# A change to a kernel

A Trainium2 kernel in raw Bass. Each change is traced through the code before it is run; then its result is given, and at the end why.

## The inputs

The reference program's inputs, by name, type and shape:

~~~text
x: float32 [6250, 96]
src: int32 [200000]
dst: int32 [200000]
edge_attr_96: float32 [200000, 96]
L0_gnn_W: float32 [96, 96]
L0_gnn_att_src: float32 [96]
L0_gnn_att_dst: float32 [96]
L0_gnn_bias: float32 [96]
L1_gnn_W_pre: float32 [96, 96]
L1_gnn_b_pre: float32 [96]
L1_gnn_W1: float32 [96, 96]
L1_gnn_b1: float32 [96]
L1_gnn_W2: float32 [96, 96]
L1_gnn_b2: float32 [96]
~~~

## The kernel

This version passes the check below. Parts that the changes do not touch are left out, as marked.

~~~python
from contextlib import ExitStack
import concourse.bass as bass
from concourse import mybir
FP32 = mybir.dt.float32
INT32 = mybir.dt.int32
INT16 = mybir.dt.int16
BF16 = mybir.dt.bfloat16
ALU = mybir.AluOpType
ACT = mybir.ActivationFunctionType
AX = mybir.AxisListType
P = 128
TILES = 8
SLOTS = 5
RING = 3
WIN = 72
SLIM = 40
# ... lines 17 to 22 left out
BOOKED = 5
PART = 7
ROW3, ROW3_PITCH = 214, 216
HOTS = 2
LAST_ROWS = (128, 128, 64)
def gnn(nc, x, src, dst, edge_attr, w0, att_src, att_dst, bias0, w_pre, b_pre, w1, b1, w2, b2, out):
    N, D = x.shape
    E = src.shape[0]
    GE = P * TILES
    GROUPS = -(-E // GE)
    ROUNDS = (GROUPS - 1) // SLOTS
    LAST = GROUPS - 1
    LAST_E = E - LAST * GE
    LAST_T = next(t for t in range(1, TILES + 1) if LAST_E % t == 0 and LAST_E // t <= P)
    assert LAST == ROUNDS * SLOTS and LAST_T == TILES // 2
    D1 = D + 1
    D2 = D + 2
# ... lines 40 to 44 left out
    NP = CHUNKS * CN
    assert NP >= N + WIN
    SLIM_G = SLIM_ROUNDS * SLOTS
    TG = GROUPS - SLIM_G
# ... lines 49 to 52 left out
    MN = MB * P
# ... lines 54 to 63 left out
    MAXW = -(-(N - 1) // SLIM)
    BITS = N.bit_length()
    ctx = ExitStack()
    with ctx:
# ... lines 68 to 73 left out
        table0 = nc.dram_tensor("table0", (N, D2), FP32, kind="Internal").ap()
        table1 = nc.dram_tensor("table1", (N, D), FP32, kind="Internal").ap()
        fetch_src = nc.dram_tensor("fetch_src", (ROUNDS, BOOKED * P), INT32, kind="Internal").ap()
        iota = sb("iota", [P, NP], mybir.dt.int16)
        node = sb("node", [P, 2 * NP])
        adst, peak = node[:, 0:NP], node[:, NP:2 * NP]
        acc = sb("acc", [D1, NP])
        x1 = sb("x1", [P, NP // P, D2])
# ... lines 82 to 84 left out
        rows = sb("rows", [P, SLOTS, TILES * D2])
# ... lines 86 to 97 left out
        onehot_x = sb("onehot_x", [P, TILES * WIN])
# ... lines 99 to 117 left out
        hot = sb("hot", [P, HOTS, PART, 3 * ROW3], BF16)
        zcol = hot[:, :, :, :].rearrange("p s i e -> p (s i e)").bitcast(FP32)[:, 0:RING * CN]\
            .rearrange("p (r n) -> p r n", r=RING)
        rows_next = hot[:, :, :, :].rearrange("p s i e -> p (s i e)").bitcast(FP32)[:, 0:SLOTS * TILES * D2]\
# ... lines 122 to 138 left out
        steps_i = sb("steps_i", [TG, 2, MAXW], INT32)
        more = sb("more", [TG, 2, MAXW])
        extra = sb("extra", [TG, 2])
        line = sb("line", [1, 2, GROUPS])
        upto = sb("upto", [1, GROUPS])
        run = sb("run", [1, GROUPS])
        win_tab = sb("win_tab", [1, 3, GROUPS + 1], INT32)
        group_no = sb("group_no", [TG, 2], INT32)
        chunk_end = sb("chunk_end", [TG, MCHUNKS], INT32)
        begun = sb("begun", [TG, MCHUNKS, 2])
        begun_col = sb("begun_col", [2 * MCHUNKS, 1])
        since = sb("since", [1, MCHUNKS])
        ready = onehot[0:1, :, :].rearrange("p s n -> p (s n)")[:, 0:ROUNDS * MCHUNKS]\
            .rearrange("p (r c) -> p r c", c=MCHUNKS)
        ready_n = sb("ready_n", [1, ROUNDS + 2])
        due_tab = sb("due_tab", [1, ROUNDS + 1], INT32)
        NB = FULL + 1
        ERA = 8
        PIECE = [NB * c // ERA for c in range(ERA + 1)]
        HC = 3 * ROW3
        assert max(b - a for a, b in zip(PIECE, PIECE[1:])) <= PART and ERA % HOTS == 0 and HC >= BOOKED * P
        key_i = sb("key_i", [P, NB], INT32)
        key = sb("key", [P, NB])
        at_tab = NB * D
        at_src = at_tab + NB * 3 * D // 2
        at_src16 = at_src + HC
        at_got = at_src16 + 3 * ROW3_PITCH // 2
        assert at_got + BOOKED * D <= 2 * NP
# ... lines 167 to 173 stand in the diff
                for i in range(8)]
        AT_LINES, AT_WINDOWS, AT_DUE, AT_SCORE = 5, 6, 8, 10
        assert AT_SCORE < CHUNKS - 1
        parts = [(0, 1), (1, 2), (2, 4), (4, 6), (6, 8), (8, CHUNKS - 1)]
        s_x = sems("s_x", len(parts) + 1)
        s_w0 = sem("s_w0")
        s_last = sem("s_last")
        s_w = sem("s_w")
        s_dsts = sem("s_dsts")
        s_const = sem("s_const")
        s_fill = sem("s_fill")
        s_prep = sem("s_prep")
        s_prepc = sem("s_prepc")
        s_line = sem("s_line")
        s_begun = sem("s_begun")
        s_since = sem("s_since")
        s_tab0 = sem("s_tab0")
        s_tab = sem("s_tab")
        s_mark = sem("s_mark")
# ... lines 193 to 226 left out
        class Edge:
            def __init__(self, n):
# ... lines 229 to 232 left out
                self.free = sem(f"e{n}_free")
                self.pad = sem(f"e{n}_pad")
                self.acc = sem(f"e{n}_acc")
# ... lines 236 to 258 left out
        g_src16 = sem("g_src16")
# ... lines 260 to 262 left out
        e0, e1 = Edge(0), Edge(1)
        t0, tx = Top("t0"), Top("tx")
        x0_acc, x1_acc = sem("x0_acc"), sem("x1_acc")
# ... lines 266 to 269 left out
        e1_hot, e1_msg, x1_hot = sem("e1_hot"), sem("e1_msg"), sem("x1_hot")
        e1_fed = sem("e1_fed")
        g_picked, PICKED = s_w0, 16 * 4
        assert BOOKED == SLOTS
# ... lines 274 to 280 left out
        p_line = bank[7][0:1, 0:2 * GROUPS]
        p_begun = bank[7][0:2 * MCHUNKS, 2 * GROUPS:2 * GROUPS + TG]
        p_since = bank[7][0:1, 0:2 * MCHUNKS]
        p_acc1, px_acc1 = bank[6][0:D, MN:MN + WIN], bank[6][0:D, 0:WIN]
# ... lines 285 to 294 left out
        def tiles_of(g):
            return LAST_T if g is LAST else TILES
# ... lines 297 to 306 left out
        def columns(c):
            return bass.ds(c * CN, CN)
        def first(it):
            return isinstance(it, int) and it == 0
# ... lines 311 to 318 left out
        def groups(eng, body, after_round=None, alone=0):
# ... lines 320 to 326 left out
            with eng.Fori(alone, SLIM_ROUNDS - 1) as it:
                one(it, SLIM, SLIM)
            one(SLIM_ROUNDS - 1, SLIM, WIN)
            with eng.Fori(SLIM_ROUNDS, ROUNDS - 1) as it:
                one(it, WIN, WIN)
            one(ROUNDS - 1, WIN, WIN)
            return body(LAST, ROUNDS, 0, (WIN,))
        def named(it, u, ws):
            return f"{u}_{ws[0]}_{isinstance(it, int)}_{it is ROUNDS}_{first(it)}_{second(it)}"
        due_regs = {}
        def due_chunks(eng, k):
            return eng.value_load(due_tab[0:1, bass.ds(k, 1)], min_val=0, max_val=(MCHUNKS + 1) * DUE)
        def due(eng, k, body, packed=None):
            if packed is None:
                packed = due_chunks(eng, k)
            with eng.If((packed & (DUE - 1)) > 0):
                if eng not in due_regs:
                    due_regs[eng] = eng.alloc_register("due"), eng.alloc_register("chunk")
                n_reg, chunk_reg = due_regs[eng]
                eng.reg_alu(n_reg, packed, DUE - 1, ALU.bitwise_and)
                eng.reg_alu(chunk_reg, packed, DUE.bit_length() - 1, ALU.logical_shift_right)
                with eng.Fori(0, eng.snap(n_reg, min_val=0, max_val=MCHUNKS)):
                    body(eng.snap(chunk_reg, min_val=0, max_val=MCHUNKS - 1))
                    eng.reg_add(chunk_reg, chunk_reg, 1)
        def rest(eng, body, last, packed=None):
            due(eng, ROUNDS, body, packed)
            last(MCHUNKS)
        def cols(half):
            return slice(half[0] * P, half[1] * P)
        def nodes(c, blocks):
            return bass.ds(c * MN, blocks * P)
        def every_chunk(*stages):
            for t in range(-max(lead for lead, _ in stages), CHUNKS):
                for lead, body in stages:
# ... lines 361 to 366 stand in the diff
                at = (it % 2) * SLOTS * TILES + u * TILES
                return flat[:, at:at + TILES]
            at = eng.snap((it & 1) * (SLOTS * TILES) + u * TILES, min_val=0, max_val=(2 * SLOTS - 1) * TILES)
            return flat[:, bass.ds(at, TILES)]
        def rounds(eng, body, alone):
            for it in range(alone):
                body(it, it % 2)
            with eng.Fori(alone // 2, (ROUNDS - 1) // 2) as pair:
                for k in range(2):
                    body(pair * 2 + k, k)
            body(ROUNDS - 1, (ROUNDS - 1) % 2)
        assert (ROUNDS - 1) % 2 == 0 and ROUNDS % 2 == 1
        def of_round(t, it, ahead=0):
            return t[bass.ds((it + ahead) * SLOTS * GE, SLOTS * GE)].rearrange("(u e) -> u e", e=GE)
        def gathered(g, it):
            return 16 * (TILES * it + (len(LAST_ROWS) if g is LAST else TILES))
        def booked(it, u):
            return u < BOOKED and it is not ROUNDS and not first(it)
        def loaded1(it, u):
            return 16 * (it + 1 + (it is ROUNDS))
        def gathered1(it, u):
            if u >= BOOKED:
# ... lines 389 to 415 left out
        def _(sp):
            def indices(u):
                sp.dma_start(src_i[:, 0, u, :], src[u * GE:(u + 1) * GE].rearrange("(p j) -> p j", j=TILES))\
                    .then_inc(e0.src[u], 16)
# ... lines 420 to 434 left out
            round_of(dst_i, dst, 0, 0, e0.dst[0])
            sp.wait_ge(e0.src[0], 16)
            round_of(src_i, src, 1, 1, e0.src[0])
# ... lines 438 to 445 left out
            sp.dma_start(acc[D:D1, :].rearrange("o (a b) -> o a b", b=P), ones[0:NP // P, :]).then_inc(s_w, 16)
            sp.dma_start(src_last[:, 0:2], src[LAST * GE:LAST * GE + 2 * P].rearrange("(p j) -> p j", j=2)).then_inc(s_last, 16)
            sp.dma_start(src_last[0:LAST_E - 2 * P, 2:3], src[LAST * GE + 2 * P:E].rearrange("(p j) -> p j", j=1))\
                .then_inc(s_last, 16)
            def store_table():
                with sp.Fori(0, CHUNKS - 1) as c:
                    sp.wait_ge(a_row, c + 1)
                    sp.dma_start(table0[bass.ds(c * CN, CN), :].rearrange("(b p) d -> p b d", p=P),
                                 x1[:, bass.ds(c * CB, CB), :]).then_inc(a_st, 16)
                sp.wait_ge(a_row, CHUNKS)
                sp.dma_start(table0[(CHUNKS - 1) * CN:N, :], x1[0:LAST_N, (CHUNKS - 1) * CB, :]).then_inc(a_st, 16)
            def last_pieces(to, of, width):
                cut = 2 * P
                for a, b, rows_n, j in ((LAST * GE, LAST * GE + cut, P, 2), (LAST * GE + cut, E, LAST_E - cut, 1)):
                    at = 0 if j == 2 else 2
                    there = to[0:rows_n, at * width:(at + j) * width]
                    if width == 1:
                        yield there, of[a:b].rearrange("(p j) -> p j", j=j)
                    else:
                        yield there, of[a:b, :].rearrange("(p j) d -> p (j d)", j=j)
            def load_last(e):
                sp.dma_start(dst_i[:, 1, 0, :], no_node[:, :]).then_inc(e.pad, 16)
                sp.wait_ge(e.pad, 16)
                for to, of in last_pieces(dst_i[:, 1, 0, :], dst, 1):
# ... lines 470 to 476 stand in the diff
                    sp.wait_ge(e0.dst[0], 16)
                round_of(dst_i, dst, it, 1 - k, e0.dst[0], 1)
                if not first(it):
                    round_of(src_i, src, it, 1 - k, e0.src[0], 1)
                if second(it):
                    pick_fetch_src()
            def pick_fetch_src():
                sp.dma_start(fetch_src.rearrange("r (e j) -> (r e) j", j=1),
                             src[0:ROUNDS * SLOTS * GE].rearrange("(e j) -> e j", j=TILES)[:, TILES - 1:TILES],
                             allow_slow_non_contiguous=True).then_inc(g_picked, 16)
            def load_round1(it, k):
                if first(it):
                    sp.wait_ge(e1.src[0], 16)
# ... lines 490 to 497 stand in the diff
                sp.wait_ge(g_src16, it + 1)
                ahead = 0 if it is ROUNDS - 1 else 1
                sp.dma_start(src_all[:, 0:BOOKED * P],
                             fetch_src[bass.ds(it + ahead, 1), :].broadcast_to([P, BOOKED * P])).then_inc(g_src, 16)
            def store_half(dram, stored):
                sp.dma_start(dram[MCHUNKS * MN:MCHUNKS * MN + HALF * P, :].rearrange("(b p) d -> p b d", p=P),
                             by_block(rowt[:, 0, :])[:, 0:HALF, :]).then_inc(stored, 16)
            def store_end(dram, stored):
                for a, b in ((0, LAST_P), (LAST_P, N - FULL * P)):
                    sp.dma_start(dram[FULL * P + a:FULL * P + b, :], by_block(rowt[:, 0, :])[a:b, REST_B - 1, :])\
                        .then_inc(stored, 16)
            def load_table(c):
                a, b = PIECE[c], PIECE[c + 1]
                full = min(b, FULL)
                landed = h_in[min(c, ERA - 2)]
                sp.dma_start(h32[:, a:full, :], table1[a * P:full * P, :].rearrange("(a p) d -> p a d", p=P))\
                    .then_inc(landed, 16)
                if full < b:
# ... lines 516 to 522 stand in the diff
                        sp.wait_ge(m_g, MCHUNKS + 1)
                        store_half(table1, m_st)
                        sp.wait_ge(m_g, MCHUNKS + 2)
                        store_end(table1, m_st)
                        load_booked_src(it)
                if it is not ROUNDS - 1:
                    load_round1(it, k)
                if first(it):
                    sp.wait_ge(h_zero, 1)
                    sp.wait_ge(m_st, STORED)
                    for c in range(ERA):
                        load_table(c)
            store_table()
            rounds(sp, load0, alone=2)
            load_last(e0)
            sp.wait_ge(e0.free, GROUPS + SLOTS)
            sp.wait_ge(g_picked, PICKED)
# ... lines 540 to 546 stand in the diff
            sp.wait_ge(f_o, MCHUNKS + 1)
            store_half(out, f_st)
            sp.wait_ge(f_o, MCHUNKS + 2)
            store_end(out, f_st)
        @block.gpsimd
        def _(pool):
            pool.memset(ident[:, :], 0.0).then_inc(s_const, 1)
            pool.wait_ge(s_const, 1)
            pool.affine_select(out=ident[:, :], in_=ident[:, :], compare_op=ALU.not_equal, fill=1.0,
                               base=0, pattern=[[-1, P]], channel_multiplier=1).then_inc(s_const, 1)
            pool.iota(group_no[:, :], pattern=[[SLIM_G, 2]], base=1, channel_multiplier=1)
            pool.iota(chunk_end[:, :], pattern=[[MN, MCHUNKS]], base=MN, channel_multiplier=0)
            pool.iota(steps_i[:, 0, :], pattern=[[SLIM, MAXW]], base=SLIM, channel_multiplier=0)
            pool.iota(steps_i[:, 1, :], pattern=[[WIN, MAXW]], base=WIN, channel_multiplier=0).then_inc(s_const, 1)
            pool.iota(key_i[:, :], pattern=[[P, NB]], base=0, channel_multiplier=1)
            pool.iota(iota[:, 0:CN], pattern=[[1, CN]], base=0, channel_multiplier=0).then_inc(s_const, 1)
# ... lines 563 to 571 stand in the diff
                for u in range(SLOTS):
                    if first(it):
                        pool.wait_ge(e0.src[u], 16)
                        for j in range(TILES):
                            row_gather(rows0(u, it)[:, j, 0:D], x, src_i[:, 0, u, j:j + 1], e0.rows[u])
                        continue
                    if u == 0:
                        pool.wait_ge(e0.src[0], 16 * (it + 1))
                        pool.sem_inc(g_go, 1)
                    if second(it):
                        if u == 0:
                            pool.wait_ge(a_st, 16 * CHUNKS)
# ... lines 584 to 590 stand in the diff
            def gather1(it, k):
                pool.wait_ge(e1.src[0], 16 * (it + 1))
# ... lines 593 to 607 stand in the diff
                for a, b in ((0, EVEN), (EVEN, n)):
                    act.dma_start(dsts[a:b, k, :],
                                  dst[(k * SLIM_G + a) * GE:(k * SLIM_G + b) * GE].rearrange("(p e) -> p e", e=GE))\
                        .then_inc(s_dsts, 16)
            tail = E - LAST * GE
            rep = 64
            assert (GE - tail) % rep == 0 and tail >= rep
            act.dma_start(dsts[TG - 1:TG, 1, 0:tail], dst[LAST * GE:E].rearrange("(p e) -> p e", p=1))\
                .then_inc(s_dsts, 16)
            act.dma_start(dsts[TG - 1:TG, 1, tail:GE].rearrange("p (a b) -> p a b", b=rep),
                          dst[E - rep:E].rearrange("(p a b) -> p a b", p=1, a=1)
                          .broadcast_to([1, (GE - tail) // rep, rep])).then_inc(s_dsts, 16)
            a, b = parts[-1]
            act.dma_start(x1[:, a * CB:b * CB, 0:D], x[a * CN:b * CN, :].rearrange("(b p) d -> p b d", p=P))\
                .then_inc(s_x[len(parts) - 1], 16)
            act.wait_ge(s_const, 4)
            for c in range(1, CHUNKS):
                last = act.activation(iota[:, columns(c)], iota[:, 0:CN], ACT.Copy, bias=float(c * CN))
            last.then_inc(s_const, 1)
            def turned(c, u, r):
                act.wait_ge(a_t, c + 1)
                act.activation(acc[0:D, columns(c)], bank[6][0:D, :], ACT.Copy).then_inc(a_tc, 1)
            def columns0(c, u, r):
                act.wait_ge(a_col, c + 1)
                act.activation(adst[:, columns(c)], bank[u][:, :], ACT.Copy)
                act.activation(zcol[:, u, :], bank[3 + u][:, :], ACT.Copy, scale=SLOPE).then_inc(a_colc, 1)
# ... lines 634 to 636 left out
            def away(g, it, u, w):
                first = act.value_load(win_tab[0:1, 0, bass.ds(g, 1)], min_val=0, max_val=(MAXW + 1) << BITS)
                act.reg_alu(act_lo[u], first, (1 << BITS) - 1, ALU.bitwise_and)
                lo = act.snap(act_lo[u], min_val=0, max_val=N - 1)
                here = dst_here(act, it, u)
                act.wait_ge(e0.dst[0], 16 * (it + 1 + (it is ROUNDS)))
                act.activation(far_dst[:, u, :], here, ACT.Copy, scale=-FAR).then_inc(e0_far, 1)
                act.wait_ge(e0_far, g + 1)
                for j in range(tiles_of(g)):
                    last = act.activation(wide(onehot[:, u, :], w)[:, j, :], iota[:, bass.ds(lo, w)], ACT.Square,
                                          scale=FAR, bias=far_dst[:, u, j:j + 1])
                last.then_inc(t0.away, 1)
            def given(g, it, u, w):
                lo = act.snap(act_lo[u], min_val=0, max_val=N - 1)
                act.wait_ge(t0.shift, g + 1)
                act.activation(p_dst[:, 0:w], adst[:, bass.ds(lo, w)], ACT.Copy)
                if first(it):
                    act.wait_ge(e0_score, g + 1)
                else:
                    act.wait_ge(e0.rows[u], gathered(g, it))
                act.activation(p_src, rows0(u, it)[:, :, D1], ACT.Copy).then_inc(t0.given, 1)
            def weights(g, it, u, ws):
                w = ws[0]
                if g is not LAST and u > 0:
                    away(g + 1, it + (u + 1) // SLOTS, (u + 1) % SLOTS, ws[1])
                act.wait_ge(t0.shift, g + 2)
                act.activation(p_slope(w, tiles_of(g)), by_half(score[:, :], w, tiles_of(g)), ACT.Copy, scale=SLOPE).then_inc(t0.slope, 1)
                act.wait_ge(t0.newp, g + 1)
                act.activation(p_newp[:, 0:w], newp[:, 0:w], ACT.Copy).then_inc(t0.newpb, 1)
                if g is not LAST:
# ... lines 667 to 673 left out
                further = act.value_load(win_tab[0:1, 1, bass.ds(g, 1)], min_val=0, max_val=MAXW)
                with act.If(further > 0):
                    before = act.value_load(win_tab[0:1, 2, bass.ds(g, 1)], min_val=0, max_val=GROUPS * MAXW)
                    with act.Fori(0, further) as k:
                        act.wait_ge(tx.score, before + k + 1)
                        act.activation(fade_x[:, 0:w], drop[:, 0:w], ACT.Exp)
                        act.activation(onehot_x[:, 0:TILES * w], score[:, 0:TILES * w], ACT.Exp).then_inc(tx.w, 1)
# ... lines 681 to 686 left out
            def middle(c, blocks=MB):
# ... lines 688 to 697 left out
                act.activation(x1[:, bass.ds(c * MB, blocks), 0:D], by_block(xs[:, 0, :])[:, 0:blocks, :], ACT.Copy)
                act.wait_ge(m_x1t, c + 1)
                act.activation(colw[0:D, 0, 0:blocks * P], p_node2[0:D, 0:blocks * P], ACT.Copy).then_inc(m_colw, 1)
                act.wait_ge(m_colw, c + 1)
                act.activation(acc[0:D, nodes(c, blocks)], colw[0:D, 0, 0:blocks * P], ACT.Copy).then_inc(m_acc, 1)
# ... lines 703 to 707 left out
                store(table1, c, m_st)
            def store(dram, c, stored):
                act.dma_start(dram[bass.ds(c * MN, MN), :].rearrange("(b p) d -> p b d", p=P),
# ... lines 711 to 714 left out
            def middle_last(c):
# ... lines 716 to 726 left out
                for k, (a, b) in enumerate(HALVES):
                    act.wait_ge(m_x1t, c + 1 + k)
                    act.activation(colw[0:D, 0, cols((a, b))], p_half[k][0:D, 0:HALF * P], ACT.Copy).then_inc(m_colw, 1)
# ... lines 730 to 736 left out
                store_third(table1, m_st)
                act.wait_ge(m_colw, c + 2)
                act.activation(acc[0:D, nodes(c, REST_B)], colw[0:D, 0, 0:REST_B * P], ACT.Copy).then_inc(m_acc, 1)
                act.activation(x1[:, bass.ds(c * MB, REST_B), 0:D], by_block(xs[:, 0, :]), ACT.Copy)
# ... lines 741 to 771 left out
                    act.activation(colw[0:D, 0, cols((a, b))], p_half[k][0:D, 0:HALF * P], ACT.Gelu, bias=b1s[:, 0:1])\
                        .then_inc(f_g1, 1)
                for k, (a, b) in enumerate(HALVES):
                    act.wait_ge(f_y2, c + 1 + k)
                    act.activation(colv[0:D, 0, cols((a, b))], p_half2[k][0:D, 0:HALF * P], ACT.Gelu, bias=b2s[:, 0:1])\
                        .then_inc(f_g2, 1)
                table_for(ACT.Sqrt, 1)
                act.wait_ge(f_st, 16 * (c + 1))
                act.wait_ge(f_var, c + 2)
                act.activation(var[:, 1, 0:REST_B], var[:, 0, 0:REST_B], ACT.Sqrt).then_inc(f_dev, 1)
                act.wait_ge(f_o, c + 2)
                store_third(out, f_st)
            def feed(g, it, u):
                here = dst_here(act, it, u)
                act.wait_ge(e1_msg, g + 1)
                act.wait_ge(e1.dst[0], loaded1(it, u))
                act.activation(p_dst1, here, ACT.Copy)
                act.wait_ge(e1.attr[u], loaded1(it, u))
                act.activation(p_attr, attr[:, u, :], ACT.Copy).then_inc(e1_fed, 1)
            def shorten_src(it):
# ... lines 792 to 799 stand in the diff
                        shorten_src(it)
                    for c in MARKED[u]:
                        act.wait_ge(h_in[min(c, ERA - 2)], 16 if c < ERA - 2 else 48)
                        act.activation(tab[:, piece(c), 0, :], h32[:, piece(c), :], ACT.Copy).then_inc(h_hi, 1)
                        act.wait_ge(h_rest, c + 1)
                        act.activation(tab[:, piece(c), 1, :], h32[:, piece(c), :], ACT.Copy).then_inc(h_mid, 1)
                if g is not LAST:
                    feed(g + 1, it + (u + 1) // SLOTS, (u + 1) % SLOTS)
            def final_due(it):
                due(act, it, final)
                if fetching(it):
                    shorten_src(it + 1)
            act.sem_inc(e1_msg, 1)
            act.sem_inc(g_src16, 1)
            act.wait_ge(h_zero, 1)
            feed(0, 0, 0)
            groups(act, ahead, final_due, alone=1)
            rest(act, final, final_last)
            act.wait_ge(f_st, STORED)
        @block.tensor
        def _(pe):
# ... lines 821 to 835 left out
            def by_column(c, u, r):
                xt = acc[0:D, columns(c)]
# ... lines 838 to 841 left out
            def lines(c, u, r):
                if c == AT_LINES:
                    pe.wait_ge(s_tab0, 1)
                    for k, n in enumerate(TAB_G):
                        pe.matmul(p_line[:, k * SLIM_G:k * SLIM_G + n], low[:, k:k + 1], ident[0:TG, 0:n],
                                  start=True, stop=True)
                        pe.matmul(p_line[:, GROUPS + k * SLIM_G:GROUPS + k * SLIM_G + n], extra[:, k:k + 1],
# ... lines 849 to 857 left out
            pe.matmul(p_acc0, zeros[:, 0:D1], zeros[:, 0:WIN], start=True, stop=True).then_inc(e0.acc, 1)
# ... lines 859 to 869 left out
            def attend(g, it, u, ws):
                w = ws[0]
                further = pe.value_load(win_tab[0:1, 1, bass.ds(g, 1)], min_val=0, max_val=MAXW)
                with pe.If(further > 0):
                    before = pe.value_load(win_tab[0:1, 2, bass.ds(g, 1)], min_val=0, max_val=GROUPS * MAXW)
                    with pe.Fori(0, further) as k:
                        spread_top(tx, before + k + 1, w)
                        pe.wait_ge(tx.w, before + k + 1)
                        window_sum(px_acc0, onehot_x[:, :], it, u, range(TILES), w).then_inc(x0_acc, 1)
                        pe.wait_ge(x0_v, (before + k + 1) * 11)
                pe.wait_ge(t0.w, g + 2)
                pe.wait_ge(e0.free, g + SLOTS)
                if g is LAST:
                    window_sum(p_acc0, onehot[:, u, :], it, u, range(LAST_T), w, LAST_T).then_inc(e0.acc, 1)
# ... lines 884 to 888 left out
                window_sum(p_acc0, onehot[:, u, :], it, u, range(TILES // 2, TILES), w).then_inc(e0.acc, 1)
# ... lines 890 to 932 left out
            pe.matmul(p_acc1, zeros[:, 0:D], zeros[:, 0:WIN], start=True, stop=True).then_inc(e1.acc, 1)
            def window1(total, hot, u, counted, w, most=TILES):
                for j in range(most):
                    last = pe.matmul(total[:, 0:w], rows1(u)[:, j, :], wide(hot, w)[:, j, :],
                                     start=j == 0, stop=j == most - 1)
                last.then_inc(counted, 1)
            def fetch(it, c):
                pe.wait_ge(g_hot, it * ERA + c + 1)
                if first(it):
# ... lines 942 to 944 left out
                for i, a in enumerate(range(PIECE[c], PIECE[c + 1])):
                    for t in range(BOOKED):
                        last = pe.matmul(p_got[t], hot[:, c % HOTS, i, t * P:(t + 1) * P],
                                         tab[:, a, :, :].rearrange("p k d -> p (k d)"), start=a == 0, stop=a == NB - 1)
                last.then_inc(g_done, 1)
            def final(c, blocks=MB):
                pe.wait_ge(f_var, c + 1)
                pe.matmul(p_node[0:D, 0:blocks * P], w1s[:, :], acc[0:D, nodes(c, blocks)], start=True, stop=True)\
                    .then_inc(f_y1, 1)
                pe.wait_ge(f_g1, c + 1)
                pe.matmul(p_node[0:D, 0:blocks * P], w2s[:, :], colw[0:D, 0, 0:blocks * P], start=True, stop=True)\
                    .then_inc(f_y2, 1)
                pe.wait_ge(f_s, c + 1)
                for b in range(blocks):
                    last = pe.transpose(p_node[:, b * D:(b + 1) * D], colv[0:D, 0, b * P:(b + 1) * P],
                                        ident[0:D, 0:D])
                last.then_inc(f_t, 1)
            def gather_sum(g, it, u, ws):
                w = ws[0]
                if g is LAST:
                    unread(10)
# ... lines 966 to 981 stand in the diff
                    for c in FETCHED[u]:
                        fetch(it, c)
            groups(pe, gather_sum, alone=1)
            left = due_chunks(pe, ROUNDS)
            pe.wait_ge(e1.free, GROUPS + SLOTS)
            def final_last(c):
                for k, half in enumerate(HALVES):
                    if k == 0:
                        pe.wait_ge(f_var, c + 1)
                    pe.matmul(p_half[k][0:D, 0:HALF * P], w1s[:, :],
                              acc[0:D, c * MN + half[0] * P:c * MN + half[1] * P], start=True, stop=True).then_inc(f_y1, 1)
                for k, half in enumerate(HALVES):
                    pe.wait_ge(f_g1, c + 1 + k)
                    pe.matmul(p_half2[k][0:D, 0:HALF * P], w2s[:, :], colw[0:D, 0, cols(half)], start=True, stop=True)\
                        .then_inc(f_y2, 1)
                for k, (a, b) in enumerate(HALVES):
                    pe.wait_ge(f_s, c + 1 + k)
                    for i in range(a, b):
                        last = pe.transpose(p_half3[k][:, (i - a) * D:(i - a + 1) * D], colv[0:D, 0, i * P:(i + 1) * P],
# ... lines 1001 to 1004 left out
        def _(v):
            v.sem_inc(e0.free, SLOTS - 1)
            v.sem_inc(e1.free, SLOTS - 1)
# ... lines 1008 to 1020 left out
            v.memset(rows[:, :, :].rearrange("p s (j d) -> p (s j) d", d=D2)[:, :, D:D1], 1.0)
# ... lines 1022 to 1034 left out
            def rows_made(c, u, r):
                x_here(v, c)
                chunk = x1[:, bass.ds(c * CB, CB), :]
# ... lines 1038 to 1042 left out
            def score_column(u):
                v.wait_ge(e0.rows[u], 16 * TILES)
# ... lines 1045 to 1048 left out
            def spans():
# ... lines 1050 to 1056 left out
                v.tensor_tensor(more[:, :, :], high[:, :, None].broadcast_to([TG, 2, MAXW]),
# ... lines 1058 to 1070 left out
            def windows_made():
# ... lines 1072 to 1075 left out
                v.tensor_copy(win_tab[:, 1, 0:GROUPS], line[:, 1, :])
                v.scalar_tensor_tensor(win_tab[:, 0, 0:GROUPS], line[:, 1, :], float(1 << BITS), line[:, 0, :], ALU.mult, ALU.add)
                v.tensor_tensor_scan(upto[:, :], run[:, :], line[:, 1, :], 0.0, ALU.mult, ALU.add).then_inc(s_v, 1)
                v.wait_ge(s_v, 5)
                v.tensor_tensor(win_tab[:, 2, 0:GROUPS], upto[:, :], line[:, 1, :], ALU.subtract).then_inc(s_tab, 1)
            def due_made():
# ... lines 1082 to 1085 left out
                v.tensor_tensor(ready[:, :, :], since[:, None, :].broadcast_to([1, ROUNDS, MCHUNKS]),
                                iota[0:1, SLOTS - 1:GROUPS - 1:SLOTS][:, :, None].broadcast_to([1, ROUNDS, MCHUNKS]),
# ... lines 1088 to 1108 left out
            def load_window(g):
                return v.value_load(win_tab[0:1, 0, bass.ds(g, 1)], min_val=0, max_val=(MAXW + 1) << BITS)
            windows = {}
            def set_window(before, now, u):
                if u == 0:
                    v.reg_mov(prev_reg, before)
                    v.reg_mov(now_reg, now)
                else:
                    windows["before"], windows["now"] = before, now
            def window(u, name):
                if u == 0:
                    windows["before"] = v.snap(prev_reg, min_val=0, max_val=N - 1)
                    windows["now"] = v.snap(now_reg, min_val=0, max_val=(MAXW + 1) << BITS)
# ... lines 1122 to 1125 left out
                lo = v.snap(lo_reg, True, min_val=0, max_val=N - 1)
                further = v.snap(further_reg, True, min_val=0, max_val=MAXW)
                return lo, further, windows["before"]
            def scores(st, lo, it, u, w):
                st.link(v.tensor_tensor(wide(other, w), over_window(dst_here(v, it, u), w),
                                        over_tiles(iota[:, bass.ds(lo, w)], w), ALU.not_equal))
# ... lines 1132 to 1136 left out
            def shift(st, lo, w):
                st.step(v.tensor_tensor(wide(score, w), wide(other, w), over_tiles(adst[:, bass.ds(lo, w)], w), ALU.add))
# ... lines 1139 to 1149 left out
            def attend(g, it, u, ws):
                w = ws[0]
                lo, further, prev = window(u, "0_" + named(it, u, ws))
                st = Steps(v, e0.v, g * STEPS0, STEPS0)
                v.wait_ge(t0.away, g + 1)
                v.wait_ge(t0.given, g + 1)
                here = bass.ds(lo, w)
# ... lines 1157 to 1160 left out
                after = None if g is LAST else load_window(g + 1)
# ... lines 1162 to 1164 left out
                if first(it) and u < SLOTS - 1:
# ... lines 1166 to 1173 left out
                before_here = bass.ds(prev, w)
                st.link(v.tensor_tensor(acc[:, before_here], acc[:, before_here], fade[:, (u - 1) % SLOTS, 0:w], ALU.mult))
                v.wait_ge(e0.acc, g + 1)
                v.tensor_tensor(acc[:, before_here], acc[:, before_here], p_acc0[:, 0:w], ALU.add).then_inc(e0.free, 1)
# ... lines 1178 to 1182 left out
                with v.If(further > 0):
                    before = v.value_load(win_tab[0:1, 2, bass.ds(g, 1)], min_val=0, max_val=GROUPS * MAXW)
                    v.reg_mov(at_reg, lo)
                    with v.Fori(0, further) as k:
                        v.wait_ge(t0.w, g + 2)
                        v.wait_ge(e0.free, g + SLOTS)
                        v.reg_add(at_reg, at_reg, w)
                        at = v.snap(at_reg, min_val=0, max_val=N - 1)
                        nx = v.snap(before + k, min_val=0, max_val=GROUPS * MAXW)
                        there = bass.ds(at, w)
# ... lines 1193 to 1206 left out
                        sx.link(v.tensor_tensor(acc[:, there], acc[:, there], fade_x[:, 0:w], ALU.mult))
                        sx.link(v.tensor_tensor(acc[:, there], acc[:, there], px_acc0[:, 0:w], ALU.add))
                        sx.done()
                if g is not LAST:
# ... lines 1211 to 1234 left out
            def middle(c, blocks=MB):
                st = Steps(v, m_v, c * 8, 8)
                v.tensor_copy(colv[:, 0, 0:blocks * P], acc[:, nodes(c, blocks)]).then_inc(m_col, 1)
# ... lines 1238 to 1243 left out
                st.link(v.tensor_tensor(y, y, x1[:, bass.ds(c * MB, blocks), 0:D], ALU.add))
# ... lines 1245 to 1266 left out
            def middle_last(c):
                st = Steps(v, m_v, c * 8, 11)
                for half in HALVES:
                    v.tensor_copy(colv[:, 0, cols(half)], acc[:, c * MN + half[0] * P:c * MN + half[1] * P])\
# ... lines 1271 to 1283 left out
            def middle_due(it):
                v.wait_ge(e0.free, it * SLOTS + 2 * SLOTS - 1)
                due(v, it, middle)
            v.wait_ge(s_w, 16 * 8)
            set_window(0, load_window(0), 0)
            prev = groups(v, attend, middle_due, alone=2)
            left = due_chunks(v, ROUNDS)
            v.wait_ge(e0.acc, GROUPS + 1)
            v.tensor_tensor(acc[:, bass.ds(prev, WIN)], acc[:, bass.ds(prev, WIN)], fade[:, 0, :], ALU.mult).then_inc(s_v, 1)
            v.wait_ge(s_v, 9)
            v.tensor_tensor(acc[:, bass.ds(prev, WIN)], acc[:, bass.ds(prev, WIN)], p_acc0, ALU.add).then_inc(e0.free, 1)
            v.wait_ge(e0.free, GROUPS + SLOTS)
            rest(v, middle, middle_last, left)
            v.memset(h32[:, FULL, :], 0.0)
            v.memset(src_all[:, BOOKED * P:HC], 0).then_inc(h_zero, 1)
            v.wait_ge(m_acc, MCHUNKS + 1)
            v.sem_inc(g_done, 1)
            v.sem_inc(g_out, 1)
            v.sem_inc(f_var, 1)
            v.tensor_copy(key[:, :], key_i[:, :])
            def marks(it, c):
                if c == 0:
                    v.wait_ge(g_src16, it + 2)
# ... lines 1307 to 1314 stand in the diff
                v.tensor_tensor(h32[:, piece(c), :], h32[:, piece(c), :], tab[:, piece(c), 0, :], ALU.subtract).then_inc(h_rest, 1)
                marks(it, c)
                v.wait_ge(h_mid, c + 1)
                v.tensor_tensor(tab[:, piece(c), 2, :], h32[:, piece(c), :], tab[:, piece(c), 1, :], ALU.subtract).then_inc(h_tab, 1)
            def taken(it, tiles):
                v.wait_ge(g_done, it * ERA + 1)
                for t in tiles:
                    last = v.tensor_reduce(got[:, t, :], p_got[t].rearrange("p (k d) -> p d k", k=3), AX.X, ALU.add)
                last.then_inc(g_out, 1)
            def marked(g, it, u, lo, w):
                v.wait_ge(e1_fed, g + 1)
                v.tensor_tensor(wide(onehot[:, u, :], w), over_window(p_dst1, w),
                                over_tiles(iota[:, bass.ds(lo, w)], w), ALU.is_equal).then_inc(e1_hot, 1)
            def multiplied(it, u, tiles):
                v.wait_ge(e1.rows[u], gathered1(it, u))
                return v.tensor_tensor(rows[:, u, 0:tiles * D], rows[:, u, 0:tiles * D], p_attr[:, 0:tiles * D], ALU.mult)
            def multiplied_fetched(it, u):
                v.wait_ge(g_out, it * 2 + (u > 0))
                at = slice((TILES - 1) * D, TILES * D)
                return v.tensor_tensor(rows[:, u, at], got[:, u, :], p_attr[:, at], ALU.mult)
            def added(g, prev, w):
                v.wait_ge(e1.acc, g + 1)
                here = bass.ds(prev, w)
                v.tensor_tensor(acc[0:D, here], acc[0:D, here], p_acc1[:, 0:w], ALU.add).then_inc(e1.free, 1)
            def message(g, it, u, ws):
                w = ws[0]
                lo, further, prev = window(u, "1_" + named(it, u, ws))
                if booked(it, u) and u == 0:
# ... lines 1343 to 1346 left out
                    multiplied_fetched(it, u).then_inc(e1_msg, 1)
                    taken(it, range(1, BOOKED))
                else:
# ... lines 1350 to 1352 left out
                    multiplied(it, u, tiles_of(g) - booked(it, u)).then_inc(e1_msg, 1)
                    added(g, prev, w)
                after = None if g is LAST else load_window(g + 1)
                with v.If(further > 0):
                    before = v.value_load(win_tab[0:1, 2, bass.ds(g, 1)], min_val=0, max_val=GROUPS * MAXW)
                    v.reg_mov(at_reg, lo)
                    with v.Fori(0, further) as k:
                        v.reg_add(at_reg, at_reg, w)
                        at = v.snap(at_reg, min_val=0, max_val=N - 1)
                        v.tensor_tensor(wide(onehot_x, w), over_window(dst_here(v, it, u), w),
                                        over_tiles(iota[:, bass.ds(at, w)], w), ALU.is_equal).then_inc(x1_hot, 1)
                        v.wait_ge(x1_acc, before + k + 1)
                        v.wait_ge(e1.free, g + SLOTS)
                        v.tensor_tensor(acc[0:D, bass.ds(at, w)], acc[0:D, bass.ds(at, w)], px_acc1[:, 0:w], ALU.add)\
                            .then_inc(x1_v, 1)
                        v.wait_ge(x1_v, before + k + 1)
                if fetching(it):
                    for c in MARKED[u]:
                        if first(it):
# ... lines 1372 to 1374 left out
                if g is not LAST:
                    set_window(lo, after, (u + 1) % SLOTS)
                if u == SLOTS - 1 and it is not ROUNDS - 1:
                    next_reg = v.alloc_register("next_" + named(it, u, ws))
                    v.reg_alu(next_reg, after, (1 << BITS) - 1, ALU.bitwise_and)
                    marked(g + 1, it + 1, 0, v.snap(next_reg, min_val=0, max_val=N - 1), ws[1])
                    multiplied(it + 1, 0, TILES - 1)
                return lo
            def final(c, blocks=MB):
                st = Steps(v, f_v, c * 7, 7)
                v.wait_ge(f_g2, c + 1)
                v.tensor_tensor(colv[0:D, 0, 0:blocks * P], colv[0:D, 0, 0:blocks * P], acc[0:D, nodes(c, blocks)],
# ... lines 1387 to 1389 left out
                st.link(v.tensor_tensor(y, by_block(p_node[:, :])[:, 0:blocks, :], x1[:, bass.ds(c * MB, blocks), 0:D],
# ... lines 1391 to 1394 left out
            def final_due(it):
                v.wait_ge(e1.free, it * SLOTS + 2 * SLOTS - 1)
# ... lines 1397 to 1400 left out
            v.wait_ge(e1.acc, GROUPS + 1)
            v.wait_ge(e1.free, GROUPS + SLOTS - 1)
            v.tensor_tensor(acc[0:D, bass.ds(prev, WIN)], acc[0:D, bass.ds(prev, WIN)], p_acc1, ALU.add)\
                .then_inc(e1.free, 1)
            v.wait_ge(e1.free, GROUPS + SLOTS)
            def final_last(c):
                st = Steps(v, f_v, c * 7, 9)
                for k, half in enumerate(HALVES):
                    v.wait_ge(f_g2, c + 1 + k)
                    v.tensor_tensor(colv[0:D, 0, cols(half)], colv[0:D, 0, cols(half)],
                                    acc[0:D, c * MN + half[0] * P:c * MN + half[1] * P], ALU.add).then_inc(f_s, 1)
# ... lines 1412 to 1439 left out
~~~

## The check

Each version is built for the chip and then run in the instruction-level simulator with its race detector on. The run must end, and the outputs must be finite and agree with the reference within bounds. A version can fail by a data race, a semaphore race, a deadlock, NaN or inf, wrong values, a read of memory that it has not written, or a refusal by the build. The simulator fills memory that was never written with NaN and refuses most reads of bytes that still belong to an earlier tile.

## Change 1, to the kernel above

~~~diff
--- before.py
+++ after.py
@@ -167,7 +167,7 @@
         h32 = node[:, 0:at_tab].rearrange("p (a d) -> p a d", d=D)
         tab = node[:, at_tab:at_src].bitcast(BF16).rearrange("p (a k d) -> p a k d", k=3, d=D)
         src_all = node[:, at_src:at_src16].bitcast(INT32)
-        src16 = node[:, at_src16:at_got].bitcast(INT16).rearrange("p (r e) -> p r e", r=3)
+        src16 = node[:, at_src16:at_got].bitcast(INT16)[:, 0:BOOKED * P]
         got = node[:, at_got:at_got + BOOKED * D].rearrange("p (u d) -> p u d", d=D)
         pair = ctx.enter_context(nc.psum_tensor("pair", [P, 2, 512], FP32))
         bank = [ctx.enter_context(nc.psum_tensor(f"bank{i}", [P, 512], FP32)) if i not in (3, 4) else pair[:, i - 3, :]
@@ -361,6 +361,8 @@
                     c = t + lead
                     if 0 <= c < CHUNKS:
                         body(c, c % RING, c // RING)
+        def summed(g):
+            return g + 2
         def dst_here(eng, it, u):
             flat = dst_i[:, :, :, :].rearrange("p b u j -> p (b u j)")
             if isinstance(it, int):
@@ -470,7 +472,7 @@
                     sp.dma_start(to, of).then_inc(e.dst[0], 16)
             def load0(it, k):
                 if not first(it):
-                    sp.wait_ge(e0.free, (it + 1) * SLOTS)
+                    sp.wait_ge(e0.acc, summed(it * SLOTS - 1))
                 if it is ROUNDS - 1:
                     return
                 if first(it):
@@ -490,8 +492,11 @@
                     sp.wait_ge(e1.dst[0], 16)
                 round_of(src_i, src, it, 1 - k, e1.src[0], 1)
                 round_of(dst_i, dst, it, 1 - k, e1.dst[0], 1)
-            def load_attr(g, u):
-                sp.wait_ge(e1.free, g + 1)
+            def load_attr(g, it, u):
+                if first(it):
+                    sp.wait_ge(e1.free, g + 1)
+                else:
+                    sp.wait_ge(e1.acc, summed(g - SLOTS))
                 sp.dma_start(attr[:, u, :], edge_attr[bass.ds(g * GE, GE), :].rearrange("(p j) d -> p (j d)", j=TILES))\
                     .then_inc(e1.attr[u], 16)
             def load_booked_src(it):
@@ -516,7 +521,7 @@
                     sp.dma_start(h32[0:N - FULL * P, FULL, :], table1[FULL * P:N, :]).then_inc(landed, 16)
             def load1(it, k):
                 for u in range(SLOTS):
-                    load_attr(it * SLOTS + u, u)
+                    load_attr(it * SLOTS + u, it, u)
                     if u == 0 and not first(it):
                         load_booked_src(it)
                     if first(it) and u == SLOTS - 2:
@@ -540,7 +545,7 @@
             round_of(src_i, src, 0, 0, e1.src[0])
             round_of(dst_i, dst, 0, 0, e1.dst[0])
             rounds(sp, load1, alone=2)
-            sp.wait_ge(e1.free, LAST + 1)
+            sp.wait_ge(e1.acc, summed(LAST - SLOTS))
             load_last(e1)
             for to, of in last_pieces(attr[:, 0, :], edge_attr, D):
                 sp.dma_start(to, of).then_inc(e1.attr[0], 16)
@@ -563,9 +568,9 @@
             pool.wait_ge(s_const, 4)
             def row_gather(to, table, at, landed):
                 pool.indirect_dma_start(to, None, table, bass.IndirectOffsetOnAxis(ap=at, axis=0)).then_inc(landed, 16)
-            def gather_last(e, free, table, width):
+            def gather_last(e, table, width):
                 pool.wait_ge(s_last, 32)
-                pool.wait_ge(free, LAST + 1)
+                pool.wait_ge(e.acc, summed(LAST - SLOTS))
                 for j, n in enumerate(LAST_ROWS):
                     row_gather(rows[0:n, 0, j * width:(j + 1) * width], table, src_last[0:n, j:j + 1], e.rows[0])
             def gather0(it, k):
@@ -584,7 +589,7 @@
                             pool.wait_ge(a_peak, CHUNKS + RING)
                         pool.wait_ge(e0.rows[u], 16 * TILES)
                     else:
-                        pool.wait_ge(e0.free, it * SLOTS + u + 1)
+                        pool.wait_ge(e0.acc, summed(it * SLOTS + u - SLOTS))
                         pool.sem_inc(g_go, 1)
                     for j in range(TILES):
                         row_gather(place0(u, it)[:, j * D2:(j + 1) * D2], table0, src_i[:, k, u, j:j + 1], e0.rows[u])
@@ -593,15 +598,15 @@
                 pool.sem_inc(g_go, 1)
                 for u in range(SLOTS):
                     if not first(it):
-                        pool.wait_ge(e1.free, it * SLOTS + u + 1)
+                        pool.wait_ge(e1.acc, summed(it * SLOTS + u - SLOTS))
                         pool.sem_inc(g_go, 1)
                     for j in range(TILES - booked(it, u)):
                         row_gather(rows[:, u, j * D:(j + 1) * D], table1, src_i[:, k, u, j:j + 1], e1.rows[u])
             rounds(pool, gather0, alone=2)
-            gather_last(e0, e0.free, table0, D2)
+            gather_last(e0, table0, D2)
             pool.wait_ge(m_st, STORED)
             rounds(pool, gather1, alone=2)
-            gather_last(e1, e1.free, table1, D)
+            gather_last(e1, table1, D)
         @block.scalar
         def _(act):
             for k, n in ((0, TG), (1, TG - 1)):
@@ -792,8 +797,7 @@
                 act.wait_ge(g_src, 16 * (it + 1))
                 if not first(it):
                     act.wait_ge(g_hot, it * ERA)
-                act.activation(src16[:, :, 0:ROW3], src_all.rearrange("p (r e) -> p r e", r=3), ACT.Copy)\
-                    .then_inc(g_src16, 1)
+                act.activation(src16, src_all[:, 0:BOOKED * P], ACT.Copy).then_inc(g_src16, 1)
             def ahead(g, it, u, ws):
                 if first(it):
                     if u == 0:
@@ -966,16 +970,17 @@
                 elif it is ROUNDS - 1 and u == SLOTS - 1:
                     pe.wait_ge(g_out, (ROUNDS - 1) * 2 + 1)
                     unread(12)
+                further = pe.value_load(win_tab[0:1, 1, bass.ds(g, 1)], min_val=0, max_val=MAXW)
+                with pe.If(further > 0):
+                    before = pe.value_load(win_tab[0:1, 2, bass.ds(g, 1)], min_val=0, max_val=GROUPS * MAXW)
+                    with pe.Fori(0, further) as k:
+                        pe.wait_ge(e1_msg, g + 2)
+                        pe.wait_ge(x1_hot, before + k + 1)
+                        window1(px_acc1, onehot_x[:, :], u, x1_acc, w)
                 pe.wait_ge(e1_hot, g + 1)
                 pe.wait_ge(e1_msg, g + 2)
                 pe.wait_ge(e1.free, g + SLOTS)
                 window1(p_acc1, onehot[:, u, :], u, e1.acc, w, tiles_of(g))
-                further = pe.value_load(win_tab[0:1, 1, bass.ds(g, 1)], min_val=0, max_val=MAXW)
-                with pe.If(further > 0):
-                    before = pe.value_load(win_tab[0:1, 2, bass.ds(g, 1)], min_val=0, max_val=GROUPS * MAXW)
-                    with pe.Fori(0, further) as k:
-                        pe.wait_ge(x1_hot, before + k + 1)
-                        window1(px_acc1, onehot_x[:, :], u, x1_acc, w)
                 if u == SLOTS - 1:
                     due(pe, it, final)
                 if fetching(it):
@@ -1307,8 +1312,7 @@
                 if not first(it) or c >= HOTS:
                     v.wait_ge(g_done, it * ERA + c - HOTS + 2)
                 for i, a in enumerate(range(PIECE[c], PIECE[c + 1])):
-                    last = v.tensor_scalar(hot[:, c % HOTS, i, :].rearrange("p (r e) -> p r e", r=3),
-                                           src16[:, :, 0:ROW3], key[:, a:a + 1], None, ALU.is_equal)
+                    last = v.tensor_scalar(hot[:, c % HOTS, i, 0:BOOKED * P], src16, key[:, a:a + 1], None, ALU.is_equal)
                 last.then_inc(g_hot, 1)
             def split_and_mark(it, c):
                 v.wait_ge(h_hi, c + 1)
~~~

### Trace

1. The diff, hunk by hunk.
 - `src16` becomes a flat view of `BOOKED * P` = 640 int16 instead of three rows at pitch 216.
 - `summed(g)` returns `g + 2`.
 - `load0` waits on `e0.acc` instead of `e0.free`, before `dst_i` and `src_i` loads.
 - `load_attr` takes `it` and waits on `e1.acc` after the first round. Its call changes to match.
 - The wait before `load_last(e1)`, and both `gather_last` waits, move from `free` to `acc`.
 - The waits of `gather0` and `gather1` before writing `rows` move the same way.
 - `shorten_src` writes 640 flat elements.
 - In `gather_sum`, the `further` block (`px_acc1`, `x1_hot`, `x1_acc`) moves ahead of the main `window1`, and gains `pe.wait_ge(e1_msg, g + 2)`.
 - `marks` writes `hot[..., 0:640]` from flat `src16`.

2. Is `summed` the right count? The zero matmul gives `e0.acc` its first 1, and each group's final `window_sum` adds one. Group 0 done is 2 and group g done is g+2. For `e1.acc`, the zero matmul and one `window1` per group give the same. `x0_acc` and `x1_acc` are separate semaphores. The formula holds.

3. Does each new wait name the same group? `e0.free` starts at SLOTS-1 = 4, and `attend(g)` adds the sum of group g-1, so it then stands at g+5. The old wait `it*SLOTS+u+1` at it=2, u=0 is 11, reached in `attend(6)`, which adds the sum of group 5. The new value is `summed(5)` = 7, matmul of group 5 complete. For `load0` at it=2, the old 15 meant the sum of group 9; the new `summed(9)` = 11 is matmul 9. For the tail, `LAST + 1` meant the sum of LAST-5, and the new wait names it too. No group is shifted; only the vector addition is dropped from the condition.

4. Which readers of the reloaded bytes could run after that matmul? In the first layer, `dst_i` is read by ScalarE in `away` and by VectorE in `scores`. `away` feeds `t0.away` and through it `t0.w`, and PE waits `t0.w` at g+2 before the main sum. The overflow loop reads destinations in `scores`. There PE runs its extra sum first and holds at `pe.wait_ge(x0_v, (before + k + 1) * 11)` before the main one. So `e0.acc` at g+2 stands behind these reads.
 On the main path after the first round, `rows` is read by `given` on ScalarE, which precedes the weights, and by PE itself. The PSUM total and `fade`, used by the later addition, are not DMA targets. The body of `rows0`/`place0` is left out, but the group named is unchanged.

5. Second layer, `attr`. `feed(g)` copies `attr[:, u, :]` and increments `e1_fed`. `marked(g)` waits `e1_fed` at g+1 and raises `e1_hot`, and PE waits `e1_hot` at g+1. Thus `e1.acc` at g-SLOTS+2 follows that copy. At it=1, u=0 the wait is `summed(0)` = 2. At it=0 the old form remains: g=4 needs `e1.free` at 5, from the first `added`. No negative group arises on that branch.

6. Second layer, destination slot. After five `load_attr` calls at it=1, the last wait is `summed(4)` = 6, so round 0 is complete before round 2 loads its slot. Could `dst_here(v, it, u)` in the overflow loop still be reading? That tensor_tensor increments `x1_hot`, and the moved PE block waits for it before the main `window1`. The wait `summed(g)` therefore covers it. In the old order it would not have, which explains the move. Extra reads of `rows1(u)` are also before the main sum on PE.
 At the tail, LAST_E fits the printed pieces 128·2 plus 64. Attribute slot 0 was last read by group LAST-5, the named group. ROUNDS is odd, so `dst_i` half 1 belongs to round ROUNDS-2, earlier still.

7. Source slots and `rows` on gpsimd. A source-index reload must follow the gathers reading it. A group's PE sum follows its landed rows, through `e1.rows` and `multiplied`, or `e0.rows` and `given`. A gather into `rows[:, u, 0:7*D]` follows PE's last read of the old rows. The fetched eighth tile is written by VectorE after an `added` that waited for later PE work.

8. Flat `src16`. The region holds 3*216/2 = 324 words, 648 int16, and 640 are taken. ScalarE writes all 640 from the DMA-filled `src_all[:, 0:640]`. VectorE reads those 640 against an fp32 scalar `key[:, a:a + 1]` and writes 640 bf16. PE reads `t * P:(t + 1) * P` for t up to 4, ending at 640. Both sides are [P, 640]. The last two columns of the old 642 have no reader in `fetch`. The `g_src16` and `g_hot` counts do not change.

9. Can the moved PE block deadlock? PE for group g waits `e1_msg` at g+2 and `x1_hot`. `message(g)` raises `e1_msg` and needs `e1.acc` at g+1 for `added`, which is group g-1, already issued by PE. It then raises `x1_hot` and waits `x1_acc`, which the block gives. Its wait `e1.free` at g+SLOTS was met by its own `added`. No cycle appears. The new `e1_msg` wait supplies the row ordering that the main sum used to supply.

10. PSUM under the new order. `p_acc1` is `bank[6][0:D, MN:MN + WIN]` and `px_acc1` is `bank[6][0:D, 0:WIN]`: one bank, same quadrants. After the last extra `window1` of g, are the waits for the main one already met? `e1_hot` g+1, `e1_msg` g+2 and `e1.free` g+5 can all stand by then, and PE has no `x1_v` wait. VectorE, released by `x1_acc`, reads `px_acc1` while PE may write `p_acc1`. The Trainium skill's PSUM page calls this a collision, even on disjoint columns. The old order had the extra sum last, and the next main sum waited for later VectorE work. The hazard is real wherever `further > 0`.

11. Is that branch taken? It runs only when a group's destinations exceed 40 or 72 nodes from the window start. The input and SLIM_ROUNDS are not printed. The split into a 40-wide part and a 72-wide part looks fitted so that the main path holds the groups, with the loop as a general fallback, but no line proves `further` is zero. With `further` zero, PE issues the same main sum behind the same three waits as before.

12. Other bank 6 timing. Before an extra sum, `x1_hot` comes after this group's `added` in VectorE order, so the old `p_acc1` read is behind it; VectorE's queue is strict FIFO. A second extra sum waits for the next `x1_hot`, behind the `x1_v` wait.

13. Weighing. The ordinary path keeps every group number and covers every displaced reader. The riskiest new access there is the early DMA into `dst_i`, closed by PE's `x1_hot`, `e1_hot` and `t0.w` waits before the counted sum. The one fault found is the unguarded `px_acc1` read beside the main sum, a bank race conditional on an overflow window. The forecast is a pass, with that race as the chief alternative.

Verdict before the run: it passes the check (chance of passing: 66 in 100).

### Result

The version failed with a semaphore race.

~~~text
SemaphoreRace: SP (I-283) increments semaphore 197:e1_src0 from 48 to 64 and is not ordered after Pool (I-1343)'s wait for it >= 48, which can be met by SP (I-204) (incremented it to 48) and also by this update: on hardware the wait may pass after either.
~~~

## Trying a fix

The message says that the SP load which raises `e1.src[0]` from 48 to 64 may come before Pool's wait for 48. `round_of(src_i, ...)` gives 16 before the rounds, and `load_round1(it)` raises it to `16 * (it + 2)`; so I-204 fits it=1 and I-283 it=2. Pool's wait is `gather1(2)`. The old `load_attr(14)` waited `e1.free` 15, the `added` of `message(10)`, which follows round 2's rows in `multiplied`. The change lets it wait for `summed(9)`, and PE's sum of group 9 needs nothing of round 2. `e1.dst[0]` has the same slip: `feed(10)` waits for 48 only after `message(9)`. SP must be ordered after the increments to `16 * (it + 1)` before it adds more. Its own waits supply that for both semaphores and keep the earlier release. In layer one `away(10)` precedes the sum of group 9, and `given(10)` likely does.

~~~diff
--- before.py
+++ after.py
@@ -488,7 +488,6 @@
                              allow_slow_non_contiguous=True).then_inc(g_picked, 16)
             def load_round1(it, k):
-                if first(it):
-                    sp.wait_ge(e1.src[0], 16)
-                    sp.wait_ge(e1.dst[0], 16)
+                sp.wait_ge(e1.src[0], 16 * (it + 1))
+                sp.wait_ge(e1.dst[0], 16 * (it + 1))
                 round_of(src_i, src, it, 1 - k, e1.src[0], 1)
                 round_of(dst_i, dst, it, 1 - k, e1.dst[0], 1)
~~~

Both counts stand at 16 * (it + 1) once SP's earlier loads land, so the new waits need no other engine and cannot deadlock. Each further increment then follows those that Pool's and ScalarE's waits counted. For it=0 the waits remain 16. The tail is ordered through `e1_hot` and `feed`. What remains is a second fault hidden so far: an order in layer one that rests on left-out lines, or the overflow sums sharing bank 6. A pass is likely. Chance of passing: 83 in 100.

The patched version passed the check.

The pass confirms that the named race is gone with SP's own waits on both counts. The patched version was not run on a chip. The patch cures the fault and keeps the early `e1.acc` release. It gives up issuing a round's index loads before SP's previous ones have landed. The `e1.dst[0]` wait was not tested alone, and the first layer's order through `given(10)` rests on left-out lines, as the try said. Two sentences of the try are too wide. `feed(10)` waits for 48 after `message(9)` raises `e1_msg` to 11, not after all of `message(9)`, whose closing `marked` waits for that feed. The fetches queued on PE before group 9's sum may also pick rows for round 2 from the indices in `fetch_src`; what that sum does not need is round 2's loads counted by `e1.src[0]` and `e1.dst[0]`.

## Why change 1 failed

The deciding rule is that of semaphore waits for at least a count. An increment that a wait did not count, but that could meet it in place of one it counted, is safe only when it is ordered after that wait or after the increments that the wait counted.

Before the change the first held. VectorE ran `multiplied(it + 1, 0, TILES - 1)` at the end of `message(9)`, and Pool fills those rows only after its wait. After the change neither held: `load_attr(14)` waits only for PE's sum of group 9, which needs `e1_msg` at 11, and VectorE raises that count earlier in `message(9)` than this `multiplied`.

A chip could be harmed. The Trainium skill's DMA page says that two DMAs in flight on one semaphore can fill a threshold before the earlier one has landed. In the failing version no printed SP wait required round 2's indices to have landed before the next load. Pool could gather with stale indices, though the earlier load would have to be very late (not run).

The trace in hindsight. Step 7 went wrong. "A source-index reload must follow the gathers reading it" looks only at the overwritten bytes, never at the `e1.src[0]` count that the reload raises. It never asked whether a finished group 9 also orders that increment after Pool's round 2 wait, or after the increments which that wait counts. Setting the reload's new count beside `16 * (it + 1)` in `gather1` shows the need for an order.

Step 3's "only the vector addition is dropped from the condition" is false too. The dropped wait also carried everything VectorE did before `added`, including its wait for the next round's rows. Step 13 weighs the ordinary path by its group numbers and readers alone, so it leaves this order out.

Step 10's `px_acc1` hazard was a different suspicion. The patched version leaves that order as the change made it, so it is still there wherever `further > 0`. Whether the run took that branch is not shown, and the pass settles nothing about it on a chip.

To carry over. When a DMA's release wait moves from a later consumer's semaphore to an earlier one, check the counter that the DMA increments as well as its buffer. The next increment must be ordered after the other engine's wait for the previous threshold, or after the increments which that wait counts.
